# A change to a kernel

A Trainium2 kernel in raw Bass. Each change is traced through the code before it is run; then its result is given, and at the end why.

## The inputs

From the reference program:

~~~python
kernel_name = 'mk_flamingo_gated_d1_seqx_r4_583c89'
~~~

The reference program's inputs, by name, type and shape:

~~~text
x: float32 [16, 128, 1024]
ctx_4096: float32 [16, 128, 1024]
g_xattn: float32 [1]
g_ffn: float32 [1]
L0_xattn_Wq: float32 [512, 128]
L0_xattn_Wk: float32 [512, 128]
L0_xattn_Wv: float32 [512, 128]
L0_xattn_Wo: float32 [128, 512]
L0_xattn_bo: float32 [128]
L0_xattn_g: float32 [1, 128, 1]
L0_ffn_A: float32 [64, 16, 1024]
L0_ffn_B: float32 [64, 1024, 16]
L0_ffn_Wr: float32 [64, 1024]
~~~

## The kernel

This version passes the check below. Parts that the changes do not touch are left out, as marked.

~~~python
import concourse.bass as bass
from concourse import mybir
from contextlib import ExitStack
import math
def flamingo_layer(nc, x, ctx, g_xattn, g_ffn, Wq, Wk, Wv, Wo, bo, g, A, B, Wr, x2_dram, out):
    f32 = mybir.dt.float32
    f32r = mybir.dt.float32r
    i32 = mybir.dt.int32
    ALU = mybir.AluOpType
    ACT = mybir.ActivationFunctionType
    AX = mybir.AxisListType
    NB, C, N = x.shape
    HD = Wq.shape[0]
    DH = 64
    P = 128
    H = HD // DH
    CH = HD // P
    BK = N // P
    HF = N // 512
    E, R = A.shape[0], A.shape[1]
    KR = E * R
    LN_EPS = 1e-5
    MIN_SS = 1e-24
    MAGIC = 1597463007
    NEWTON = 3
    NCH = 2 + 3 * NEWTON
    NEG = -3.0e38
    def started(b):
        return not (isinstance(b, int) and b == 0)
    def wait_apart(eng, turns, *waits):
        for sem, value in waits:
# ... lines 32 to 47 left out
    def three_pass(psum, whi, wlo, mhi, mlo, start, stop):
        nc.tensor.matmul(psum, whi, mhi, start=start, stop=False)
        nc.tensor.matmul(psum, wlo, mhi, start=False, stop=False)
        return nc.tensor.matmul(psum, whi, mlo, start=False, stop=stop)
    outer = ExitStack()
    with outer:
        def const(name, shape, dt=f32):
            return outer.enter_context(nc.sbuf_tensor(name, shape, dt))
        def osem(name):
            return outer.enter_context(nc.semaphore(name))
        ident = const("ident", [P, P])
        ident_r = const("ident_r", [P, P], f32r)
        gates = const("gates", [P, 2])
        ps = outer.enter_context(nc.psum_tensor("ps", [P, 8, 512], f32))
        psK = ps[:, 0:2, :]
        psQ = ps[:, 2:4, :]
        psT = ps[:, 4:6, :]
        psX = ps[:, 6:8, :]
        with ExitStack() as ph:
            def sb(name, shape, dt=f32):
                return ph.enter_context(nc.sbuf_tensor(name, shape, dt))
            def sem(name):
                return ph.enter_context(nc.semaphore(name))
# ... lines 71 to 102 left out
            bn = sb("bn", [P, HF, 6])
# ... lines 104 to 117 left out
                sem("stats_step"), sem("var_step"), sem("nbias_done"), sem("xn_done"))
# ... lines 119 to 140 left out
            def _(sp):
                def load(dst, src, b, s):
                    sp.dma_start(dst, src[bass.ds(b, 1)].rearrange("o p n -> (o p) n")).then_inc(s, 16)
                load(ctx_in[:, :], ctx, 0, ctx_loaded)
                load(x_in[:, :], x, 0, x_loaded)
                load(x_res[:, :], x, 0, xres_loaded)
                sp.wait_ge(xn_done, 1)
                load(x_in[:, :], x, 1, x_loaded)
                def body(b, head, tail, late, ahead):
                    if late:
                        wait_apart(sp, sp_turns, (x2_done, b - 1))
                        sp.dma_start(x2_dram[bass.ds(b - 2, 1)].rearrange("o p n -> (o p) n"),
                                     x2[:, :]).then_inc(x2_stored, 16)
                        if tail:
                            load(x_res[:, :], x, b - 1, xres_loaded)
                    if ahead:
                        wait_apart(sp, sp_turns, (c_T, 2 * b + 2))
                        wait_apart(sp, sp_turns, (ctx_lo, b + 1))
                        load(ctx_in[:, :], ctx, b + 1, ctx_loaded)
# ... lines 160 to 191 left out
                def normalise(b, p):
                    pool.wait_ge(q_rec, 4 * b + p + 1)
                    v = qe[:, p % 2, :].rearrange("p (h d) -> p h d", d=DH)
                    w = qrec[:, p % 2, :].unsqueeze(2).broadcast_to([P, 2 * H, DH])
                    nc.gpsimd.tensor_tensor(v, v, w, ALU.mult).then_inc(q_norm, 1)
# ... lines 197 to 352 left out
            def _(dve):
# ... lines 354 to 356 left out
                NS = HF + 2
                def stats(b):
                    dve.wait_ge(x_loaded, 16 * (b + 1))
                    for h in range(HF):
                        nc.vector.bn_stats(bn[:, h, :], x_in[:, 512 * h:512 * h + 512]).then_inc(stats_step, 1)
                    wait_apart(dve, dve_turns, (stats_step, NS * b + HF), *([(nbias_done, b)] if started(b) else []))
                    nc.vector.bn_aggr(mv[:, :], bn[:, :, :].rearrange("p a b -> p (a b)")).then_inc(stats_step, 1)
                    dve.wait_ge(stats_step, NS * b + HF + 1)
                    nc.vector.tensor_scalar(var[:, :], mv[:, 1:2], LN_EPS, None, ALU.add).then_inc(stats_step, 1)
# ... lines 366 to 442 left out
                def gated(b, h):
                    dve.wait_ge(rn_mm, 2 * b + h + 1)
                    v = slice(512 * h, 512 * h + 512)
                    nc.vector.scalar_tensor_tensor(usb[:, v], osb[:, v], gcol[:, 0:1], psT[:, h, :],
                                                   ALU.mult, ALU.mult).then_inc(u_done, 1)
# ... lines 448 to 728 left out
        ffn_phase(nc, outer, ident, ident_r, gates, ps, started, wait_apart, rsqrt_step, three_pass, A, B, Wr, x2_dram, out)
def ffn_phase(nc, outer, ident, ident_r, gates, ps, started, wait_apart, rsqrt_step, three_pass, A, B, Wr, x2_dram, out):
    f32 = mybir.dt.float32
    f32r = mybir.dt.float32r
    ALU = mybir.AluOpType
    ACT = mybir.ActivationFunctionType
    AX = mybir.AxisListType
    NB, T, D = out.shape
    E, R = A.shape[0], A.shape[1]
    KR = E * R
    P = 128
    DC = D // P
    KC = KR // P
    EC = E // KC
    SCALING = 32.0 / R
    LN_EPS = 1e-5
    NEWTON, NCH = 3, 11
    NEG = -3.0e38
    ND = P // 16
    with ExitStack() as ph:
        def sb(name, shape, dt=f32):
            return ph.enter_context(nc.sbuf_tensor(name, shape, dt))
        def sem(name):
            return ph.enter_context(nc.semaphore(name))
        NSTG = 4
        stage = sb("stage", [P, NSTG, D])
        b_stage = sb("b_stage", [P, 2, D])
        wr_stage = sb("wr_stage", [E, D])
        aT = [sb("aT_hi", [P, DC, KR], f32r), sb("aT_lo", [P, DC, KR], f32r)]
        bT = [sb("bT_hi", [P, KC, D], f32r), sb("bT_lo", [P, KC, D], f32r)]
        wrT = [sb("wrT_hi", [P, DC, E], f32r), sb("wrT_lo", [P, DC, E], f32r)]
        gf = sb("gf", [P, 1])
        x2b = sb("x2b", [P, 2, D])
        y = sb("y", [P, D])
        yT = [sb("yT_hi", [P, DC, T], f32r), sb("yT_lo", [P, DC, T], f32r)]
        hg = sb("hg", [P, KR])
        hT = [sb("hT_hi", [P, KC, T], f32r), sb("hT_lo", [P, KC, T], f32r)]
        res = sb("res", [P, 2, D])
        bn = sb("bn2", [P, 2, 6])
        mv = sb("mv2", [P, 2])
        s1, y1, t1 = sb("s1", [P, 1]), sb("y1", [P, 1]), sb("t1", [P, 1])
        nb1 = sb("nb1", [P, 1])
# ... lines 771 to 780 left out
        st_loaded = [sem(f"st_loaded{n}") for n in range(NSTG)]
        wr_loaded = sem("wr_loaded")
        w_T, w_hi, w_lo, gf_done = sem("w2_T"), sem("w2_hi"), sem("w2_lo"), sem("gf_done")
        b_ready = sem("b_ready")
        x2_loaded = [sem("x2_loaded0"), sem("x2_loaded1")]
        out_stored = [sem("out_stored0"), sem("out_stored1")]
        stats_step, newton_step, nb_done, y_done = (
            sem("stats2_step"), sem("newton2_step"), sem("nb2_done"), sem("y_done"))
        y_T, y_hi, y_lo = sem("y_T"), sem("y_hi"), sem("y_lo")
        sc_mm, top_step, sc_exp = sem("sc_mm"), sem("top_step"), sem("sc_exp")
        h_mm, hg_done, h_T, h_hi, h_lo = (
            sem("h_mm"), sem("hg_done"), sem("h_T"), sem("h_hi"), sem("h_lo"))
        f_mm, res_done = sem("f_mm"), sem("res_done")
        psH, psF, psT, psS = ps[:, 0:2, :], ps[:, 2:4, :], ps[:, 4:6, :], ps[:, 6, 0:E]
        TB = 8
        TOP = 11
        a_rows = A.rearrange("(k e) r d -> k (e r) d", e=EC)
        b_rows = B.rearrange("(k e) (p d) r -> k p e (d r)", e=EC, d=ND)
        tasks = [("a", k) for k in range(KC)] + [("b", k) for k in range(KC)]
        block = ph.enter_context(nc.Block())
        @block.sync
        def _(sp):
            sp.dma_start(wr_stage[:, :], Wr).then_inc(wr_loaded, 16)
            for t, (kind, k) in enumerate(tasks):
                if t >= NSTG and tasks[t - NSTG][0] == "a":
                    sp.wait_ge(w_T, 2 * (t - NSTG) + 2)
                elif t >= NSTG:
                    sp.wait_ge(b_ready, tasks[t - NSTG][1] + 1)
                if kind == "a":
                    sp.dma_start(stage[:, t % NSTG, :], a_rows[k]).then_inc(st_loaded[t % NSTG], 16)
                else:
                    sp.dma_start(stage[:, t % NSTG, :].rearrange("p (e w) -> p e w", e=EC),
                                 b_rows[k]).then_inc(st_loaded[t % NSTG], 16)
            def load(b, half, value):
                sp.dma_start(x2b[:, half, :],
                             x2_dram[bass.ds(b, 1)].rearrange("o p n -> (o p) n")).then_inc(x2_loaded[half], 16)
            load(0, 0, 0)
            load(1, 1, 0)
            def pair(i, last):
                for half in range(2):
                    b = 2 * i + half
                    sp.wait_ge(res_done, 2 * b + 2)
                    sp.dma_start(out[bass.ds(b, 1)].rearrange("o p n -> (o p) n"),
                                 res[:, half, :]).then_inc(out_stored[half], 16)
                    if not last:
                        load(b + 2, half, 0)
            with sp.Fori(0, NB // 2 - 1) as i:
                pair(i, False)
            pair(NB // 2 - 1, True)
            for half in range(2):
                sp.wait_ge(out_stored[half], 16 * (NB // 2))
        def weight_part(part, kind, k, h, u):
            bank = ps[:, u % TB, :]
            if kind == "a":
                return (aT[part][:, 4 * h:4 * h + 4, k * P:k * P + P], bank.rearrange("p (n r) -> p n r", r=P))
            dst = bT[part][:, k, :].rearrange("p (q d) -> p q d", d=ND)[:, :, 4 * h:4 * h + 4]
            return dst, bank.rearrange("p (n q) -> p q n", q=P)
        @block.tensor
        def _(pe):
            for t, (kind, k) in enumerate(tasks):
                if kind == "a":
                    pe.wait_ge(st_loaded[t % NSTG], 16 * (t // NSTG + 1))
                else:
                    pe.wait_ge(b_ready, k + 1)
                for h in range(2):
                    u = 2 * t + h
                    if u >= TB:
                        pe.wait_ge(w_lo, u - TB + 1)
                    for n in range(4):
                        m = 4 * h + n
                        if kind == "a":
# ... lines 852 to 854 left out
                        last = nc.tensor.transpose(ps[:, u % TB, n * P:n * P + P], src, ident[:, :])
                    last.then_inc(w_T, 1)
            pe.wait_ge(wr_loaded, 16)
            u = 2 * len(tasks)
            pe.wait_ge(w_lo, u - TB + 1)
            for m in range(DC):
                last = nc.tensor.transpose(ps[:, u % TB, m * E:m * E + E], wr_stage[:, m * P:m * P + P],
                                           ident[0:E, 0:E])
            last.then_inc(w_T, 1)
            pe.wait_ge(w_lo, u + 1)
            def tr_y(b, before):
                pe.wait_ge(y_done, b + 1)
                for h in range(2):
                    if before is not None:
                        pe.wait_ge(h_lo, 2 * before + h + 1)
                    for n in range(4):
                        w = (4 * h + n) * P
                        last = nc.tensor.transpose(psT[:, h, n * P:n * P + P], y[:, w:w + P], ident[:, :])
                    last.then_inc(y_T, 1)
            def scores(b):
                pe.wait_ge(y_lo, 2 * b + 2)
                if started(b):
                    pe.wait_ge(top_step, TOP * (b - 1) + 1)
                for m in range(DC):
                    last = three_pass(psS, yT[0][:, m, :], yT[1][:, m, :], wrT[0][:, m, :], wrT[1][:, m, :],
                                      m == 0, m == DC - 1)
                last.then_inc(sc_mm, 1)
            def up(b, g):
                if started(b):
                    pe.wait_ge(hg_done, 2 * b - 2 + g + 1)
                v = slice(512 * g, 512 * g + 512)
                for m in range(DC):
                    last = three_pass(psH[:, g, :], yT[0][:, m, :], yT[1][:, m, :], aT[0][:, m, v], aT[1][:, m, v],
                                      m == 0, m == DC - 1)
                last.then_inc(h_mm, 1)
            def tr_h(b, g, nxt):
                pe.wait_ge(hg_done, 2 * b + g + 1)
                if nxt:
                    pe.wait_ge(y_lo, 2 * b + 2 + g + 1)
                elif not nxt:
                    pe.wait_ge(h_lo, 2 * b - 2 + g + 1)
                for n in range(4):
                    w = (4 * g + n) * P
                    last = nc.tensor.transpose(psT[:, g, n * P:n * P + P], hg[:, w:w + P], ident[:, :])
                last.then_inc(h_T, 1)
            def down(b, g):
                if started(b):
                    pe.wait_ge(res_done, 2 * b - 2 + g + 1)
                v = slice(512 * g, 512 * g + 512)
                for m in range(KC):
                    if g == 0 and m in (0, KC // 2):
                        pe.wait_ge(h_lo, 2 * b + 1 + m // (KC // 2))
                    last = three_pass(psF[:, g, :], hT[0][:, m, :], hT[1][:, m, :], bT[0][:, m, v], bT[1][:, m, v],
                                      m == 0, m == KC - 1)
                last.then_inc(f_mm, 1)
            tr_y(0, None)
            scores(0)
            def body(b, nxt):
                up(b, 0)
                up(b, 1)
                if nxt:
                    tr_y(b + 1, None if isinstance(b, int) and b == 0 else b - 1)
                tr_h(b, 0, nxt)
                tr_h(b, 1, nxt)
                if nxt:
                    scores(b + 1)
                down(b, 0)
                down(b, 1)
# ... lines 923 to 927 left out
        def _(act):
            nc.scalar.activation(gf[:, :], gates[:, 1:2], ACT.Copy, scale=SCALING).then_inc(gf_done, 1)
            for t, (kind, k) in enumerate(tasks):
                for h in range(2):
                    u = 2 * t + h
                    act.wait_ge(w_T, u + 1)
                    dst, src = weight_part(0, kind, k, h, u)
                    nc.scalar.activation(dst, src, ACT.Copy).then_inc(w_hi, 1)
            u = 2 * len(tasks)
            act.wait_ge(w_T, u + 1)
            nc.scalar.activation(wrT[0][:, :, :].rearrange("p a b -> p (a b)"), ps[:, u % TB, :],
                                 ACT.Copy).then_inc(w_hi, 1)
            def normalise(b, half):
                act.wait_ge(nb_done, b + 1)
                if started(b):
                    act.wait_ge(y_T, 2 * b)
                nc.scalar.activation(y[:, :], x2b[:, half, :], ACT.Identity, bias=nb1[:, 0:1],
                                     scale=y1[:, 0:1]).then_inc(y_done, 1)
            def hi_y(b):
                for h in range(2):
                    act.wait_ge(y_T, 2 * b + h + 1)
                    nc.scalar.activation(yT[0][:, 4 * h:4 * h + 4, :],
                                         psT[:, h, :].rearrange("p (n c) -> p n c", c=P),
                                         ACT.Copy).then_inc(y_hi, 1)
            def exp_scores(b):
                act.wait_ge(top_step, TOP * b + 3)
                nc.scalar.activation(ex[:, :], sc[:, :], ACT.Exp, bias=neg_top[:, 0:1]).then_inc(sc_exp, 1)
            def body(b, half, nxt):
                if nxt:
                    normalise(b + 1, 1 - half)
                    hi_y(b + 1)
                for g in range(2):
                    act.wait_ge(h_T, 2 * b + g + 1)
                    nc.scalar.activation(hT[0][:, 4 * g:4 * g + 4, :],
                                         psT[:, g, :].rearrange("p (n c) -> p n c", c=P),
                                         ACT.Copy).then_inc(h_hi, 1)
                if nxt:
                    exp_scores(b + 1)
            normalise(0, 0)
            hi_y(0)
            exp_scores(0)
            body(0, 0, True)
            with act.Fori(0, NB // 2 - 1) as i:
                body(2 * i + 1, 1, True)
                body(2 * i + 2, 0, True)
            body(NB - 1, 1, False)
        @block.vector
        def _(dve):
            def reorder(k):
                t = KC + k
                dve.wait_ge(st_loaded[t % NSTG], 16 * (t // NSTG + 1))
                if k >= 2:
                    dve.wait_ge(w_T, 2 * (t - 2) + 2)
                nc.vector.tensor_copy(b_stage[:, k % 2, :].rearrange("p (d e r) -> p e d r", e=EC, d=ND),
                                      stage[:, t % NSTG, :].rearrange("p (e d r) -> p e d r", e=EC, d=ND)
                                      ).then_inc(b_ready, 1)
            for t, (kind, k) in enumerate(tasks):
                if t + 1 >= KC and t + 1 < 2 * KC:
                    reorder(t + 1 - KC)
                for h in range(2):
                    u = 2 * t + h
                    dve.wait_ge(w_hi, u + 1)
                    dst, src = weight_part(1, kind, k, h, u)
                    hi, _ = weight_part(0, kind, k, h, u)
                    nc.vector.tensor_tensor(dst, src, hi.bitcast(f32), ALU.subtract).then_inc(w_lo, 1)
            u = 2 * len(tasks)
            dve.wait_ge(w_hi, u + 1)
            nc.vector.tensor_tensor(wrT[1][:, :, :].rearrange("p a b -> p (a b)"), ps[:, u % TB, :],
                                    wrT[0][:, :, :].rearrange("p a b -> p (a b)").bitcast(f32),
                                    ALU.subtract).then_inc(w_lo, 1)
            dve.wait_ge(gf_done, 1)
            NS = 4
            def stats(b, half, value):
                dve.wait_ge(x2_loaded[half], value)
                for h in range(2):
                    nc.vector.bn_stats(bn[:, h, :], x2b[:, half, 512 * h:512 * h + 512]).then_inc(stats_step, 1)
                wait_apart(dve, dve_turns, (stats_step, NS * b + 2), *([(y_done, b)] if started(b) else []))
                nc.vector.bn_aggr(mv[:, :], bn[:, :, :].rearrange("p a b -> p (a b)")).then_inc(stats_step, 1)
                dve.wait_ge(stats_step, NS * b + 3)
                nc.vector.tensor_scalar(s1[:, :], mv[:, 1:2], LN_EPS, None, ALU.add).then_inc(stats_step, 1)
                dve.wait_ge(stats_step, NS * b + 4)
                for k in range(NCH):
                    rsqrt_step(dve, k, y1[:, :], t1[:, :], s1[:, :], newton_step, NCH * b)
                dve.wait_ge(newton_step, NCH * (b + 1))
                nc.vector.scalar_tensor_tensor(nb1[:, :], mv[:, 0:1], -1.0, y1[:, :], ALU.mult,
                                               ALU.mult).then_inc(nb_done, 1)
            def lo_y(b):
                for h in range(2):
                    dve.wait_ge(y_hi, 2 * b + h + 1)
                    nc.vector.tensor_tensor(yT[1][:, 4 * h:4 * h + 4, :],
                                            psT[:, h, :].rearrange("p (n c) -> p n c", c=P),
                                            yT[0][:, 4 * h:4 * h + 4, :].bitcast(f32),
                                            ALU.subtract).then_inc(y_lo, 1)
            def route(b):
                step = [0]
                def link(ins, alone=False):
                    step[0] += 1
                    ins.then_inc(top_step, 1)
# ... lines 1026 to 1043 left out
            def gated(b, g):
                dve.wait_ge(h_mm, 2 * b + g + 1)
                if started(b):
                    dve.wait_ge(h_T, 2 * b)
                n = 512 // R
                nc.vector.tensor_tensor(hg[:, 512 * g:512 * g + 512].rearrange("p (e r) -> p e r", r=R),
                                        psH[:, g, :].rearrange("p (e r) -> p e r", r=R),
                                        gate[:, n * g:n * g + n].unsqueeze(2).broadcast_to([P, n, R]),
                                        ALU.mult).then_inc(hg_done, 1)
            def lo_h(b):
                for g in range(2):
                    dve.wait_ge(h_hi, 2 * b + g + 1)
                    nc.vector.tensor_tensor(hT[1][:, 4 * g:4 * g + 4, :],
                                            psT[:, g, :].rearrange("p (n c) -> p n c", c=P),
                                            hT[0][:, 4 * g:4 * g + 4, :].bitcast(f32),
                                            ALU.subtract).then_inc(h_lo, 1)
            def result(b, half, pairs):
                for g in range(2):
                    dve.wait_ge(f_mm, 2 * b + g + 1)
                    if g == 0 and started(pairs):
                        dve.wait_ge(out_stored[half], 16 * pairs)
                    v = slice(512 * g, 512 * g + 512)
                    nc.vector.scalar_tensor_tensor(res[:, half, v], psF[:, g, :], gf[:, 0:1], x2b[:, half, v],
                                                   ALU.mult, ALU.add).then_inc(res_done, 1)
            def body(b, half, pairs, nxt):
                if nxt:
                    loads = pairs + 1 + half
                    stats(b + 1, 1 - half, 16 * loads)
                gated(b, 0)
                gated(b, 1)
                if nxt:
                    lo_y(b + 1)
                lo_h(b)
                if nxt:
                    route(b + 1)
                result(b, half, pairs)
            stats(0, 0, 16)
            lo_y(0)
            route(0)
            body(0, 0, 0, True)
            body(1, 1, 0, True)
            with dve.Fori(1, NB // 2 - 1) as i:
                body(2 * i, 0, i, True)
                body(2 * i + 1, 1, i, True)
            body(NB - 2, 0, NB // 2 - 1, True)
            body(NB - 1, 1, NB // 2 - 1, False)
_INS = ["x", "ctx_4096", "g_xattn", "g_ffn", "L0_xattn_Wq", "L0_xattn_Wk", "L0_xattn_Wv", "L0_xattn_Wo",
        "L0_xattn_bo", "L0_xattn_g", "L0_ffn_A", "L0_ffn_B", "L0_ffn_Wr"]
def kernel(**inputs):
# ... lines 1093 to 1098 left out
    for name in _INS:
        a = _np.ascontiguousarray(inputs[name])
        arrays[f"in_{name}"] = a
        args.append(nc.dram_tensor(f"in_{name}", a.shape, _mybir.dt.from_np(a.dtype), kind="ExternalInput").ap())
    shape = tuple(inputs["x"].shape)
    scratch = nc.dram_tensor("x2_scratch", shape, _mybir.dt.float32, kind="Internal").ap()
    out = nc.dram_tensor("out_0", shape, _mybir.dt.float32, kind="ExternalOutput").ap()
# ... lines 1106 to 1109 left out
~~~

## The check

Each version is built for the chip and then run in the instruction-level simulator with its race detector on. The run must end, and the outputs must be finite and agree with the reference within bounds. A version can fail by a data race, a semaphore race, a deadlock, NaN or inf, wrong values, a read of memory that it has not written, or a refusal by the build. The simulator fills memory that was never written with NaN and refuses most reads of bytes that still belong to an earlier tile.

## Change 1, to the kernel above

~~~diff
--- before.py
+++ after.py
@@ -58,6 +58,8 @@
         ident = const("ident", [P, P])
         ident_r = const("ident_r", [P, P], f32r)
         gates = const("gates", [P, 2])
+        stage = const("stage", [P, 4, A.shape[2]])
+        st_loaded = [osem(f"st_loaded{n}") for n in range(4)]
         ps = outer.enter_context(nc.psum_tensor("ps", [P, 8, 512], f32))
         psK = ps[:, 0:2, :]
         psQ = ps[:, 2:4, :]
@@ -144,6 +146,8 @@
                 load(ctx_in[:, :], ctx, 0, ctx_loaded)
                 load(x_in[:, :], x, 0, x_loaded)
                 load(x_res[:, :], x, 0, xres_loaded)
+                for t in range(4):
+                    load_weight_rows(sp, t, A, B, stage, st_loaded, None, None)
                 sp.wait_ge(xn_done, 1)
                 load(x_in[:, :], x, 1, x_loaded)
                 def body(b, head, tail, late, ahead):
@@ -726,8 +730,29 @@
                         tr_k(b, 3, ("q", b, 1))
                         shift_q(b, 3)
                 run(pe, body)
-        ffn_phase(nc, outer, ident, ident_r, gates, ps, started, wait_apart, rsqrt_step, three_pass, A, B, Wr, x2_dram, out)
-def ffn_phase(nc, outer, ident, ident_r, gates, ps, started, wait_apart, rsqrt_step, three_pass, A, B, Wr, x2_dram, out):
+        ffn_phase(nc, ident, gates, ps, stage, st_loaded, started, wait_apart, rsqrt_step, three_pass, A, B, Wr,
+                  x2_dram, out)
+def load_weight_rows(sp, t, A, B, stage, st_loaded, b_ready, w_T):
+    E, R, D = A.shape
+    P = 128
+    EC, KC, ND = P // R, E * R // P, D // P
+    slots = len(st_loaded)
+    if t >= slots:
+        before = t - slots
+        if before < KC:
+            sp.wait_ge(w_T, 2 * before + 2)
+        else:
+            k = before - KC
+            sp.wait_ge(b_ready[k % 2], k // 2 + 1)
+    slot = stage[:, t % slots, :]
+    if t < KC:
+        sp.dma_start(slot, A.rearrange("(k e) r d -> k (e r) d", e=EC)[t]).then_inc(st_loaded[t % slots], 16)
+    else:
+        sp.dma_start(slot.rearrange("p (e w) -> p e w", e=EC),
+                     B.rearrange("(k e) (p d) r -> k p e (d r)", e=EC, d=ND)[t - KC]
+                     ).then_inc(st_loaded[t % slots], 16)
+def ffn_phase(nc, ident, gates, ps, stage, st_loaded, started, wait_apart, rsqrt_step, three_pass, A, B, Wr,
+              x2_dram, out):
     f32 = mybir.dt.float32
     f32r = mybir.dt.float32r
     ALU = mybir.AluOpType
@@ -744,26 +769,28 @@
     LN_EPS = 1e-5
     NEWTON, NCH = 3, 11
     NEG = -3.0e38
-    ND = P // 16
+    ND = D // P
+    SLOTS = 4
     with ExitStack() as ph:
         def sb(name, shape, dt=f32):
             return ph.enter_context(nc.sbuf_tensor(name, shape, dt))
         def sem(name):
             return ph.enter_context(nc.semaphore(name))
-        NSTG = 4
-        stage = sb("stage", [P, NSTG, D])
+        NSTG = len(st_loaded)
         b_stage = sb("b_stage", [P, 2, D])
         wr_stage = sb("wr_stage", [E, D])
         aT = [sb("aT_hi", [P, DC, KR], f32r), sb("aT_lo", [P, DC, KR], f32r)]
         bT = [sb("bT_hi", [P, KC, D], f32r), sb("bT_lo", [P, KC, D], f32r)]
-        wrT = [sb("wrT_hi", [P, DC, E], f32r), sb("wrT_lo", [P, DC, E], f32r)]
+        wrT = sb("wrT", [P, DC, E])
         gf = sb("gf", [P, 1])
-        x2b = sb("x2b", [P, 2, D])
+        x2_own = sb("x2_own", [P, 2, D])
+        x2b = [x2_own[:, 0, :], x2_own[:, 1, :], stage[:, 0, :], stage[:, 1, :]]
+        res = b_stage
         y = sb("y", [P, D])
+        yf = sb("yf", [P, DC, T])
         yT = [sb("yT_hi", [P, DC, T], f32r), sb("yT_lo", [P, DC, T], f32r)]
         hg = sb("hg", [P, KR])
         hT = [sb("hT_hi", [P, KC, T], f32r), sb("hT_lo", [P, KC, T], f32r)]
-        res = sb("res", [P, 2, D])
         bn = sb("bn2", [P, 2, 6])
         mv = sb("mv2", [P, 2])
         s1, y1, t1 = sb("s1", [P, 1]), sb("y1", [P, 1]), sb("t1", [P, 1])
@@ -778,148 +805,174 @@
         grec = sb("grec", [P, 1])
         gate = sb("gate", [P, E])
         dve_turns = sem("dve2_turns")
-        st_loaded = [sem(f"st_loaded{n}") for n in range(NSTG)]
-        wr_loaded = sem("wr_loaded")
+        wr_loaded, wr_T, wr_done = sem("wr_loaded"), sem("wr_T"), sem("wr_done")
         w_T, w_hi, w_lo, gf_done = sem("w2_T"), sem("w2_hi"), sem("w2_lo"), sem("gf_done")
-        b_ready = sem("b_ready")
-        x2_loaded = [sem("x2_loaded0"), sem("x2_loaded1")]
+        b_ready = [sem("b_ready0"), sem("b_ready1")]
+        x2_loaded = [sem(f"x2_loaded{n}") for n in range(SLOTS)]
         out_stored = [sem("out_stored0"), sem("out_stored1")]
         stats_step, newton_step, nb_done, y_done = (
             sem("stats2_step"), sem("newton2_step"), sem("nb2_done"), sem("y_done"))
-        y_T, y_hi, y_lo = sem("y_T"), sem("y_hi"), sem("y_lo")
+        y_T, y_full, y_hi, y_lo = sem("y_T"), sem("y_full"), sem("y_hi"), sem("y_lo")
         sc_mm, top_step, sc_exp = sem("sc_mm"), sem("top_step"), sem("sc_exp")
         h_mm, hg_done, h_T, h_hi, h_lo = (
             sem("h_mm"), sem("hg_done"), sem("h_T"), sem("h_hi"), sem("h_lo"))
         f_mm, res_done = sem("f_mm"), sem("res_done")
-        psH, psF, psT, psS = ps[:, 0:2, :], ps[:, 2:4, :], ps[:, 4:6, :], ps[:, 6, 0:E]
-        TB = 8
+        psH, psF, psY, psG, psS = ps[:, 0:2, :], ps[:, 2:4, :], ps[:, 4:6, :], ps[:, 6, :], ps[:, 7, 0:E]
         TOP = 11
-        a_rows = A.rearrange("(k e) r d -> k (e r) d", e=EC)
-        b_rows = B.rearrange("(k e) (p d) r -> k p e (d r)", e=EC, d=ND)
-        tasks = [("a", k) for k in range(KC)] + [("b", k) for k in range(KC)]
+        def bank_of(u):
+            return u % 4 if u < 2 * KC else (2, 3, 6)[(u - 2 * KC) % 3]
+        def weight_part(part, t, h):
+            bank = ps[:, bank_of(2 * t + h), :]
+            if t < KC:
+                return (aT[part][:, 4 * h:4 * h + 4, t * P:t * P + P], bank.rearrange("p (n r) -> p n r", r=P))
+            dst = bT[part][:, t - KC, :].rearrange("p (q d) -> p q d", d=ND)[:, :, 4 * h:4 * h + 4]
+            return dst, bank.rearrange("p (n q) -> p q n", q=P)
+        def reorder(copy, k):
+            return copy(b_stage[:, k % 2, :].rearrange("p (d e r) -> p e d r", e=EC, d=ND),
+                        stage[:, (KC + k) % NSTG, :].rearrange("p (e d r) -> p e d r", e=EC, d=ND)
+                        ).then_inc(b_ready[k % 2], 1)
         block = ph.enter_context(nc.Block())
         @block.sync
         def _(sp):
+            def load(b, slot):
+                sp.dma_start(x2b[slot],
+                             x2_dram[bass.ds(b, 1)].rearrange("o p n -> (o p) n")).then_inc(x2_loaded[slot], 16)
+            load(0, 0)
             sp.dma_start(wr_stage[:, :], Wr).then_inc(wr_loaded, 16)
-            for t, (kind, k) in enumerate(tasks):
-                if t >= NSTG and tasks[t - NSTG][0] == "a":
-                    sp.wait_ge(w_T, 2 * (t - NSTG) + 2)
-                elif t >= NSTG:
-                    sp.wait_ge(b_ready, tasks[t - NSTG][1] + 1)
-                if kind == "a":
-                    sp.dma_start(stage[:, t % NSTG, :], a_rows[k]).then_inc(st_loaded[t % NSTG], 16)
-                else:
-                    sp.dma_start(stage[:, t % NSTG, :].rearrange("p (e w) -> p e w", e=EC),
-                                 b_rows[k]).then_inc(st_loaded[t % NSTG], 16)
-            def load(b, half, value):
-                sp.dma_start(x2b[:, half, :],
-                             x2_dram[bass.ds(b, 1)].rearrange("o p n -> (o p) n")).then_inc(x2_loaded[half], 16)
-            load(0, 0, 0)
-            load(1, 1, 0)
-            def pair(i, last):
-                for half in range(2):
-                    b = 2 * i + half
+            for t in range(NSTG, 2 * KC):
+                load_weight_rows(sp, t, A, B, stage, st_loaded, b_ready, w_T)
+                if t == NSTG + 1:
+                    load(1, 1)
+            for slot in (2, 3):
+                k = KC - NSTG + slot - 2
+                sp.wait_ge(b_ready[k % 2], k // 2 + 1)
+                load(slot, slot)
+            def group(i, last):
+                for j in range(SLOTS):
+                    b = SLOTS * i + j
                     sp.wait_ge(res_done, 2 * b + 2)
                     sp.dma_start(out[bass.ds(b, 1)].rearrange("o p n -> (o p) n"),
-                                 res[:, half, :]).then_inc(out_stored[half], 16)
+                                 res[:, j % 2, :]).then_inc(out_stored[j % 2], 16)
                     if not last:
-                        load(b + 2, half, 0)
-            with sp.Fori(0, NB // 2 - 1) as i:
-                pair(i, False)
-            pair(NB // 2 - 1, True)
+                        load(b + SLOTS, j)
+            with sp.Fori(0, NB // SLOTS - 1) as i:
+                group(i, False)
+            group(NB // SLOTS - 1, True)
             for half in range(2):
                 sp.wait_ge(out_stored[half], 16 * (NB // 2))
-        def weight_part(part, kind, k, h, u):
-            bank = ps[:, u % TB, :]
-            if kind == "a":
-                return (aT[part][:, 4 * h:4 * h + 4, k * P:k * P + P], bank.rearrange("p (n r) -> p n r", r=P))
-            dst = bT[part][:, k, :].rearrange("p (q d) -> p q d", d=ND)[:, :, 4 * h:4 * h + 4]
-            return dst, bank.rearrange("p (n q) -> p q n", q=P)
+        @block.gpsimd
+        def _(pool):
+            for k in range(1, KC, 2):
+                t = KC + k
+                pool.wait_ge(st_loaded[t % NSTG], 16 * (t // NSTG + 1))
+                if k >= 2:
+                    pool.wait_ge(w_T, 2 * (t - 2) + 2)
+                reorder(nc.gpsimd.tensor_copy, k)
+            def lo_y(b):
+                for h in range(2):
+                    n = slice(4 * h, 4 * h + 4)
+                    pool.wait_ge(y_hi, 2 * b + h + 1)
+                    nc.gpsimd.tensor_tensor(yT[1][:, n, :], yf[:, n, :], yT[0][:, n, :].bitcast(f32),
+                                            ALU.subtract).then_inc(y_lo, 1)
+            lo_y(0)
+            with pool.Fori(1, NB) as b:
+                lo_y(b)
         @block.tensor
         def _(pe):
-            for t, (kind, k) in enumerate(tasks):
-                if kind == "a":
+            def weight(t):
+                if t < KC:
                     pe.wait_ge(st_loaded[t % NSTG], 16 * (t // NSTG + 1))
                 else:
-                    pe.wait_ge(b_ready, k + 1)
+                    k = t - KC
+                    pe.wait_ge(b_ready[k % 2], k // 2 + 1)
                 for h in range(2):
                     u = 2 * t + h
-                    if u >= TB:
-                        pe.wait_ge(w_lo, u - TB + 1)
+                    ahead = 4 if t < KC else min(3, u - 2 * KC + 1)
+                    if u >= ahead:
+                        pe.wait_ge(w_lo, u - ahead + 1)
                     for n in range(4):
                         m = 4 * h + n
-                        if kind == "a":
+                        if t < KC:
                             src = stage[:, t % NSTG, m * P:m * P + P]
                         else:
                             src = b_stage[:, k % 2, m * P:m * P + P]
-                        last = nc.tensor.transpose(ps[:, u % TB, n * P:n * P + P], src, ident[:, :])
+                        last = nc.tensor.transpose(ps[:, bank_of(u), n * P:n * P + P], src, ident[:, :])
                     last.then_inc(w_T, 1)
-            pe.wait_ge(wr_loaded, 16)
-            u = 2 * len(tasks)
-            pe.wait_ge(w_lo, u - TB + 1)
-            for m in range(DC):
-                last = nc.tensor.transpose(ps[:, u % TB, m * E:m * E + E], wr_stage[:, m * P:m * P + P],
-                                           ident[0:E, 0:E])
-            last.then_inc(w_T, 1)
-            pe.wait_ge(w_lo, u + 1)
-            def tr_y(b, before):
+            def tr_y(b):
                 pe.wait_ge(y_done, b + 1)
                 for h in range(2):
-                    if before is not None:
-                        pe.wait_ge(h_lo, 2 * before + h + 1)
+                    if started(b):
+                        pe.wait_ge(y_full, 2 * b - 2 + h + 1)
                     for n in range(4):
                         w = (4 * h + n) * P
-                        last = nc.tensor.transpose(psT[:, h, n * P:n * P + P], y[:, w:w + P], ident[:, :])
+                        last = nc.tensor.transpose(psY[:, h, n * P:n * P + P], y[:, w:w + P], ident[:, :])
                     last.then_inc(y_T, 1)
             def scores(b):
-                pe.wait_ge(y_lo, 2 * b + 2)
+                pe.wait_ge(y_full, 2 * b + 2)
                 if started(b):
                     pe.wait_ge(top_step, TOP * (b - 1) + 1)
                 for m in range(DC):
-                    last = three_pass(psS, yT[0][:, m, :], yT[1][:, m, :], wrT[0][:, m, :], wrT[1][:, m, :],
-                                      m == 0, m == DC - 1)
+                    last = nc.tensor.matmul(psS, yf[:, m, :], wrT[:, m, :], start=m == 0, stop=m == DC - 1)
                 last.then_inc(sc_mm, 1)
-            def up(b, g):
+            def up(b, g, chunks):
+                if g == 0 and chunks[0] == 0:
+                    pe.wait_ge(y_lo, 2 * b + 2)
                 if started(b):
                     pe.wait_ge(hg_done, 2 * b - 2 + g + 1)
                 v = slice(512 * g, 512 * g + 512)
-                for m in range(DC):
+                for m in chunks:
                     last = three_pass(psH[:, g, :], yT[0][:, m, :], yT[1][:, m, :], aT[0][:, m, v], aT[1][:, m, v],
                                       m == 0, m == DC - 1)
-                last.then_inc(h_mm, 1)
-            def tr_h(b, g, nxt):
+                if chunks[-1] == DC - 1:
+                    last.then_inc(h_mm, 1)
+            def tr_h(b, g):
                 pe.wait_ge(hg_done, 2 * b + g + 1)
-                if nxt:
-                    pe.wait_ge(y_lo, 2 * b + 2 + g + 1)
-                elif not nxt:
-                    pe.wait_ge(h_lo, 2 * b - 2 + g + 1)
+                if g == 1 or started(b):
+                    pe.wait_ge(h_lo, 2 * b + g)
+                else:
+                    pe.wait_ge(w_lo, 4 * KC)
                 for n in range(4):
                     w = (4 * g + n) * P
-                    last = nc.tensor.transpose(psT[:, g, n * P:n * P + P], hg[:, w:w + P], ident[:, :])
+                    last = nc.tensor.transpose(psG[:, n * P:n * P + P], hg[:, w:w + P], ident[:, :])
                 last.then_inc(h_T, 1)
-            def down(b, g):
+            def down(b):
+                for part in range(2):
+                    pe.wait_ge(h_lo, 2 * b + part + 1)
+                    for g in range(2):
+                        if part == 0 and started(b):
+                            pe.wait_ge(res_done, 2 * b - 2 + g + 1)
+                        v = slice(512 * g, 512 * g + 512)
+                        for m in range(KC // 2 * part, KC // 2 * (part + 1)):
+                            last = three_pass(psF[:, g, :], hT[0][:, m, :], hT[1][:, m, :], bT[0][:, m, v],
+                                              bT[1][:, m, v], m == 0, m == KC - 1)
+                        if part == 1:
+                            last.then_inc(f_mm, 1)
+            def body(b, nxt):
                 if started(b):
-                    pe.wait_ge(res_done, 2 * b - 2 + g + 1)
-                v = slice(512 * g, 512 * g + 512)
-                for m in range(KC):
-                    if g == 0 and m in (0, KC // 2):
-                        pe.wait_ge(h_lo, 2 * b + 1 + m // (KC // 2))
-                    last = three_pass(psF[:, g, :], hT[0][:, m, :], hT[1][:, m, :], bT[0][:, m, v], bT[1][:, m, v],
-                                      m == 0, m == KC - 1)
-                last.then_inc(f_mm, 1)
-            tr_y(0, None)
-            scores(0)
-            def body(b, nxt):
-                up(b, 0)
-                up(b, 1)
+                    up(b, 0, range(DC))
                 if nxt:
-                    tr_y(b + 1, None if isinstance(b, int) and b == 0 else b - 1)
-                tr_h(b, 0, nxt)
-                tr_h(b, 1, nxt)
+                    tr_y(b + 1)
+                tr_h(b, 0)
+                if started(b):
+                    up(b, 1, range(DC))
                 if nxt:
                     scores(b + 1)
-                down(b, 0)
-                down(b, 1)
+                tr_h(b, 1)
+                down(b)
+            for t in range(KC):
+                weight(t)
+                if t == 1:
+                    pe.wait_ge(wr_loaded, 16)
+                    for m in range(DC):
+                        last = nc.tensor.transpose(ps[:, 7, m * E:m * E + E], wr_stage[:, m * P:m * P + P],
+                                                   ident[0:E, 0:E])
+                    last.then_inc(wr_T, 1)
+            tr_y(0)
+            pe.wait_ge(wr_done, 1)
+            scores(0)
+            for k in range(KC):
+                weight(KC + k)
+                up(0, 2 * k // KC, range(2 * k % KC, 2 * k % KC + 2))
             body(0, True)
             with pe.Fori(1, NB - 1) as b:
                 body(b, True)
@@ -927,80 +980,92 @@
         @block.scalar
         def _(act):
             nc.scalar.activation(gf[:, :], gates[:, 1:2], ACT.Copy, scale=SCALING).then_inc(gf_done, 1)
-            for t, (kind, k) in enumerate(tasks):
+            def hi_weight(t):
                 for h in range(2):
-                    u = 2 * t + h
-                    act.wait_ge(w_T, u + 1)
-                    dst, src = weight_part(0, kind, k, h, u)
+                    act.wait_ge(w_T, 2 * t + h + 1)
+                    dst, src = weight_part(0, t, h)
                     nc.scalar.activation(dst, src, ACT.Copy).then_inc(w_hi, 1)
-            u = 2 * len(tasks)
-            act.wait_ge(w_T, u + 1)
-            nc.scalar.activation(wrT[0][:, :, :].rearrange("p a b -> p (a b)"), ps[:, u % TB, :],
-                                 ACT.Copy).then_inc(w_hi, 1)
-            def normalise(b, half):
+            def normalise(b, slot):
                 act.wait_ge(nb_done, b + 1)
                 if started(b):
                     act.wait_ge(y_T, 2 * b)
-                nc.scalar.activation(y[:, :], x2b[:, half, :], ACT.Identity, bias=nb1[:, 0:1],
+                nc.scalar.activation(y[:, :], x2b[slot], ACT.Identity, bias=nb1[:, 0:1],
                                      scale=y1[:, 0:1]).then_inc(y_done, 1)
-            def hi_y(b):
+            def full_y(b):
+                if started(b):
+                    act.wait_ge(sc_mm, b)
+                    act.wait_ge(y_lo, 2 * b)
                 for h in range(2):
                     act.wait_ge(y_T, 2 * b + h + 1)
-                    nc.scalar.activation(yT[0][:, 4 * h:4 * h + 4, :],
-                                         psT[:, h, :].rearrange("p (n c) -> p n c", c=P),
-                                         ACT.Copy).then_inc(y_hi, 1)
+                    nc.scalar.activation(yf[:, 4 * h:4 * h + 4, :],
+                                         psY[:, h, :].rearrange("p (n c) -> p n c", c=P),
+                                         ACT.Copy).then_inc(y_full, 1)
+            def hi_y(b):
+                act.wait_ge(y_full, 2 * b + 2)
+                if started(b):
+                    act.wait_ge(h_mm, 2 * b)
+                for h in range(2):
+                    n = slice(4 * h, 4 * h + 4)
+                    nc.scalar.activation(yT[0][:, n, :], yf[:, n, :], ACT.Copy).then_inc(y_hi, 1)
+            def hi_h(b, g):
+                act.wait_ge(h_T, 2 * b + g + 1)
+                nc.scalar.activation(hT[0][:, 4 * g:4 * g + 4, :], psG.rearrange("p (n c) -> p n c", c=P),
+                                     ACT.Copy).then_inc(h_hi, 1)
             def exp_scores(b):
                 act.wait_ge(top_step, TOP * b + 3)
                 nc.scalar.activation(ex[:, :], sc[:, :], ACT.Exp, bias=neg_top[:, 0:1]).then_inc(sc_exp, 1)
-            def body(b, half, nxt):
+            def body(b, slot, nxt, nxt2):
                 if nxt:
-                    normalise(b + 1, 1 - half)
+                    full_y(b + 1)
+                hi_h(b, 0)
+                hi_h(b, 1)
+                if nxt:
                     hi_y(b + 1)
-                for g in range(2):
-                    act.wait_ge(h_T, 2 * b + g + 1)
-                    nc.scalar.activation(hT[0][:, 4 * g:4 * g + 4, :],
-                                         psT[:, g, :].rearrange("p (n c) -> p n c", c=P),
-                                         ACT.Copy).then_inc(h_hi, 1)
-                if nxt:
                     exp_scores(b + 1)
-            normalise(0, 0)
+                if nxt2:
+                    normalise(b + 2, (slot + 2) % SLOTS)
+            for t in range(KC):
+                hi_weight(t)
+                if t == 2:
+                    act.wait_ge(wr_T, 1)
+                    nc.scalar.activation(wrT[:, :, :].rearrange("p a b -> p (a b)"), ps[:, 7, :],
+                                         ACT.Copy).then_inc(wr_done, 1)
+                if t == 5:
+                    normalise(0, 0)
+            full_y(0)
             hi_y(0)
+            hi_weight(KC)
             exp_scores(0)
-            body(0, 0, True)
-            with act.Fori(0, NB // 2 - 1) as i:
-                body(2 * i + 1, 1, True)
-                body(2 * i + 2, 0, True)
-            body(NB - 1, 1, False)
+            for k in range(1, KC):
+                hi_weight(KC + k)
+                if k == 4:
+                    normalise(1, 1)
+            for b in range(SLOTS):
+                body(b, b, True, True)
+            with act.Fori(1, NB // SLOTS - 1) as i:
+                for j in range(SLOTS):
+                    body(SLOTS * i + j, j, True, True)
+            for j in range(SLOTS):
+                body(NB - SLOTS + j, j, j < SLOTS - 1, j < SLOTS - 2)
         @block.vector
         def _(dve):
-            def reorder(k):
+            def lo_weight(t):
+                for h in range(2):
+                    dve.wait_ge(w_hi, 2 * t + h + 1)
+                    dst, src = weight_part(1, t, h)
+                    hi, _ = weight_part(0, t, h)
+                    nc.vector.tensor_tensor(dst, src, hi.bitcast(f32), ALU.subtract).then_inc(w_lo, 1)
+            def reorder_even(k):
                 t = KC + k
                 dve.wait_ge(st_loaded[t % NSTG], 16 * (t // NSTG + 1))
                 if k >= 2:
                     dve.wait_ge(w_T, 2 * (t - 2) + 2)
-                nc.vector.tensor_copy(b_stage[:, k % 2, :].rearrange("p (d e r) -> p e d r", e=EC, d=ND),
-                                      stage[:, t % NSTG, :].rearrange("p (e d r) -> p e d r", e=EC, d=ND)
-                                      ).then_inc(b_ready, 1)
-            for t, (kind, k) in enumerate(tasks):
-                if t + 1 >= KC and t + 1 < 2 * KC:
-                    reorder(t + 1 - KC)
+                reorder(nc.vector.tensor_copy, k)
+            NS = 4
+            def stats(b, slot, uses):
+                dve.wait_ge(x2_loaded[slot], 16 * (uses + 1))
                 for h in range(2):
-                    u = 2 * t + h
-                    dve.wait_ge(w_hi, u + 1)
-                    dst, src = weight_part(1, kind, k, h, u)
-                    hi, _ = weight_part(0, kind, k, h, u)
-                    nc.vector.tensor_tensor(dst, src, hi.bitcast(f32), ALU.subtract).then_inc(w_lo, 1)
-            u = 2 * len(tasks)
-            dve.wait_ge(w_hi, u + 1)
-            nc.vector.tensor_tensor(wrT[1][:, :, :].rearrange("p a b -> p (a b)"), ps[:, u % TB, :],
-                                    wrT[0][:, :, :].rearrange("p a b -> p (a b)").bitcast(f32),
-                                    ALU.subtract).then_inc(w_lo, 1)
-            dve.wait_ge(gf_done, 1)
-            NS = 4
-            def stats(b, half, value):
-                dve.wait_ge(x2_loaded[half], value)
-                for h in range(2):
-                    nc.vector.bn_stats(bn[:, h, :], x2b[:, half, 512 * h:512 * h + 512]).then_inc(stats_step, 1)
+                    nc.vector.bn_stats(bn[:, h, :], x2b[slot][:, 512 * h:512 * h + 512]).then_inc(stats_step, 1)
                 wait_apart(dve, dve_turns, (stats_step, NS * b + 2), *([(y_done, b)] if started(b) else []))
                 nc.vector.bn_aggr(mv[:, :], bn[:, :, :].rearrange("p a b -> p (a b)")).then_inc(stats_step, 1)
                 dve.wait_ge(stats_step, NS * b + 3)
@@ -1011,13 +1076,6 @@
                 dve.wait_ge(newton_step, NCH * (b + 1))
                 nc.vector.scalar_tensor_tensor(nb1[:, :], mv[:, 0:1], -1.0, y1[:, :], ALU.mult,
                                                ALU.mult).then_inc(nb_done, 1)
-            def lo_y(b):
-                for h in range(2):
-                    dve.wait_ge(y_hi, 2 * b + h + 1)
-                    nc.vector.tensor_tensor(yT[1][:, 4 * h:4 * h + 4, :],
-                                            psT[:, h, :].rearrange("p (n c) -> p n c", c=P),
-                                            yT[0][:, 4 * h:4 * h + 4, :].bitcast(f32),
-                                            ALU.subtract).then_inc(y_lo, 1)
             def route(b):
                 step = [0]
                 def link(ins, alone=False):
@@ -1044,49 +1102,57 @@
             def gated(b, g):
                 dve.wait_ge(h_mm, 2 * b + g + 1)
                 if started(b):
-                    dve.wait_ge(h_T, 2 * b)
+                    dve.wait_ge(h_T, 2 * b - 1 + g)
                 n = 512 // R
                 nc.vector.tensor_tensor(hg[:, 512 * g:512 * g + 512].rearrange("p (e r) -> p e r", r=R),
                                         psH[:, g, :].rearrange("p (e r) -> p e r", r=R),
                                         gate[:, n * g:n * g + n].unsqueeze(2).broadcast_to([P, n, R]),
                                         ALU.mult).then_inc(hg_done, 1)
-            def lo_h(b):
-                for g in range(2):
-                    dve.wait_ge(h_hi, 2 * b + g + 1)
-                    nc.vector.tensor_tensor(hT[1][:, 4 * g:4 * g + 4, :],
-                                            psT[:, g, :].rearrange("p (n c) -> p n c", c=P),
-                                            hT[0][:, 4 * g:4 * g + 4, :].bitcast(f32),
-                                            ALU.subtract).then_inc(h_lo, 1)
-            def result(b, half, pairs):
+            def lo_h(b, g):
+                dve.wait_ge(h_hi, 2 * b + g + 1)
+                nc.vector.tensor_tensor(hT[1][:, 4 * g:4 * g + 4, :], psG.rearrange("p (n c) -> p n c", c=P),
+                                        hT[0][:, 4 * g:4 * g + 4, :].bitcast(f32),
+                                        ALU.subtract).then_inc(h_lo, 1)
+            def result(b, slot, stores):
                 for g in range(2):
                     dve.wait_ge(f_mm, 2 * b + g + 1)
-                    if g == 0 and started(pairs):
-                        dve.wait_ge(out_stored[half], 16 * pairs)
+                    if g == 0 and started(stores):
+                        dve.wait_ge(out_stored[slot % 2], 16 * stores)
                     v = slice(512 * g, 512 * g + 512)
-                    nc.vector.scalar_tensor_tensor(res[:, half, v], psF[:, g, :], gf[:, 0:1], x2b[:, half, v],
+                    nc.vector.scalar_tensor_tensor(res[:, slot % 2, v], psF[:, g, :], gf[:, 0:1], x2b[slot][:, v],
                                                    ALU.mult, ALU.add).then_inc(res_done, 1)
-            def body(b, half, pairs, nxt):
-                if nxt:
-                    loads = pairs + 1 + half
-                    stats(b + 1, 1 - half, 16 * loads)
+            def body(i, slot, nxt, nxt2):
+                b = SLOTS * i + slot
                 gated(b, 0)
+                lo_h(b, 0)
+                if nxt2:
+                    stats(b + 2, (slot + 2) % SLOTS, i + (slot + 2) // SLOTS)
                 gated(b, 1)
-                if nxt:
-                    lo_y(b + 1)
-                lo_h(b)
+                lo_h(b, 1)
                 if nxt:
                     route(b + 1)
-                result(b, half, pairs)
-            stats(0, 0, 16)
-            lo_y(0)
+                result(b, slot, 2 * i + slot // 2)
+            dve.wait_ge(gf_done, 1)
+            for t in range(KC):
+                lo_weight(t)
+                if t == 3:
+                    stats(0, 0, 0)
+                if t == KC - 2:
+                    reorder_even(0)
             route(0)
-            body(0, 0, 0, True)
-            body(1, 1, 0, True)
-            with dve.Fori(1, NB // 2 - 1) as i:
-                body(2 * i, 0, i, True)
-                body(2 * i + 1, 1, i, True)
-            body(NB - 2, 0, NB // 2 - 1, True)
-            body(NB - 1, 1, NB // 2 - 1, False)
+            for k in range(KC):
+                if k % 2 == 1 and k + 1 < KC:
+                    reorder_even(k + 1)
+                lo_weight(KC + k)
+                if k == 1:
+                    stats(1, 1, 0)
+            for j in range(SLOTS):
+                body(0, j, True, True)
+            with dve.Fori(1, NB // SLOTS - 1) as i:
+                for j in range(SLOTS):
+                    body(i, j, True, True)
+            for j in range(SLOTS):
+                body(NB // SLOTS - 1, j, j < SLOTS - 1, j < SLOTS - 2)
 _INS = ["x", "ctx_4096", "g_xattn", "g_ffn", "L0_xattn_Wq", "L0_xattn_Wk", "L0_xattn_Wv", "L0_xattn_Wo",
         "L0_xattn_bo", "L0_xattn_g", "L0_ffn_A", "L0_ffn_B", "L0_ffn_Wr"]
 def kernel(**inputs):
~~~

### Trace

1. Hunks, in order.
- `stage` [P,4,D] and `st_loaded[0..3]` move to the outer scope.
- Phase-1 SP loads tasks 0..3 into `stage`.
- New `load_weight_rows`.
- Buffers: `wrT` and `yf` in f32; `x2b` has four slots, 2 and 3 being `stage[:,0]` and `stage[:,1]`; `res = b_stage`.
- Semaphores: `b_ready[2]`, `x2_loaded[4]`, `wr_T`, `wr_done`, `y_full`. Banks: psH 0-1, psF 2-3, psY 4-5, psG 6, psS 7; `bank_of`.
- SP reordered. A new GpSimd block runs the odd reorders and `lo_y`.
- PE, ACT and DVE get new prologues and bodies.

2. Shapes. `ND` was 8, so D=1024 and DC=8. psH has two banks, so KR=1024 and KC=8. `m*E` over 8 chunks fills bank 7, so E=64. Phase 1 gains 16 KiB per partition; its buffers are left out, so no total can be formed. Phase 2 per partition: stage 16, b_stage 8, wr_stage 4, aT 64, bT 64, wrT 2, x2_own 8, y 4, yf 4, yT 8, hg 4, hT 8 = 194 KiB. The old list, with wrT 4, res 8 and no yf, gave 200, so space shrinks.

3. Stage reuse. Task t=4..11 waits for `w_T >= 2*before+2`, the transposes of task t-4. Task t=12..15 waits for `b_ready[k%2] >= k//2+1` with k=0..3, the reorder that read that slot. Slot 2 of x2b is stage 0, last read by reorder k=4 (t=12). SP computes k=8-4+0=4 and waits for `b_ready[0] >= 3`, which covers k=0,2,4. Slot 3 gives k=5 and `b_ready[1] >= 3`. Each `st_loaded[n]` has one DMA in flight at a time. Closed.

4. Weight banks. Part A uses u%4 and waits for `w_lo >= u-3`. Part B: u=16 on bank 2 waits 16, u=17 on bank 3 waits 16, u=18 on bank 6 waits 16, u=19 on bank 2 waits 17, which is the lo of u=16. u=31 on bank 2 waits 29, the lo of u=28, also bank 2. `up(0,0,..)` writes bank 0 after `weight(8)` saw `w_lo >= 16`. `tr_h(0,0)` waits for `w_lo >= 32` before bank 6 and before `down(0)`. Bank 7: the wr transposes are copied out, and `wr_done` precedes `scores(0)`. `res` writes into `b_stage` follow `f_mm`, which follows those reads. No clash.

5. Does the prologue deadlock? DVE `route(0)` needs `scores(0)`, which needs `full_y(0)`, after `tr_y(0)` and `normalise(0,0)` (ACT t=5, after `stats(0)` at DVE t=3). `reorder_even(0)` needs task 8's load, gated by `w_T >= 10`. PE `weight(8)` then runs, ACT runs `hi_weight(8)` and then `exp_scores(0)`, and route ends. PE's `up(0,..)` needs `y_lo >= 2` from Pool. Pool first does all odd reorders, and k=3 waits for `w_T >= 2*(11-2)+2 = 20`, the transposes of `weight(9)`.

6. Follow that. PE order is `weight(8)`, `up(0,0,range(0,2))`, `weight(9)`. The first `up` has `g == 0 and chunks[0] == 0`, so it runs `pe.wait_ge(y_lo, 2)`. Only `lo_y` on Pool increments `y_lo`; the DVE copy is removed by the diff. Pool order is reorder k=1, k=3, k=5, k=7, then `lo_y(0)`.
- k=1, t=9: waits for `st_loaded[1] >= 48`. SP loads t=9 after `w_T >= 12`. Met; `b_ready[1]`=1.
- k=3, t=11: `st_loaded[3] >= 48` needs `w_T >= 16`, which is met. Then `pool.wait_ge(w_T, 20)`.
- `w_T` counts two per `weight`: 16 after tasks 0..7 and 18 after `weight(8)`. The wr transposes now increment `wr_T`, so they add nothing.
- PE stops at `y_lo >= 2` with `w_T`=18. Pool stops at `w_T >= 20` with `y_lo`=0.
Each wait is a program-order wait on its own sequencer, placed before the instruction the other engine needs. No schedule breaks the cycle, so the deadlock is certain.

7. Is anything met before the stall? Accesses up to that point:
- ACT `normalise(0,0)` reads x2b[0] behind `nb_done`, which follows `x2_loaded[0] >= 16`.
- `full_y(0)` reads psY behind `y_T`. `hi_y(0)` reads `yf` behind `y_full >= 2`, a same-engine wait that is present.
- `scores(0)` reads `yf` behind `y_full >= 2` and `wrT` behind `wr_done`. A plain f32 matmul is new in `scores`; the Trainium skill's "TensorE: Matmul & The Clock Gate" names fp32 as a weight input dtype, only without fast weight load.
- `wrT` copy reads all 512 columns of bank 7, all written by eight transposes of 64 columns on 128 partitions.
- `tr_y(0)` writes banks 4-5, which no weight uses now.
- ACT's hi and DVE's lo read one bank in turn through `w_hi`.
- Pool reorder k=1 writes `b_stage[:,1]` first; both operands are SBUF. Pool's `lo_y` reads `yf` and `yT[0]` in SBUF, so GpSimd touches no PSUM. It writes an f32r tile; whether Pool may do that, the Trainium skill does not say.
- ACT after `exp_scores(0)` stalls at `hi_weight(9)` on `w_T >= 19`. DVE does `lo_weight(8)`, then `reorder_even(2)` with `w_T >= 18`, which is met and covers the read of `b_stage[:,0]` by `weight(8)`, then stalls at `lo_weight(9)`.
- SP loads t=12 and t=13 behind `b_ready[0] >= 1` and `b_ready[1] >= 1`, t=14 behind `b_ready[0] >= 2`, then stalls at t=15.
No unordered access appears here. The body of `route` and the phase-1 blocks are left out.

8. Steady state, briefly, not reached. ACT `hi_h(b,0)` overwrites hT[0] behind `h_T`, and `tr_h(b,0)` follows `down(b-1)` in PE order; the skill's "PSUM — Partial Sum Buffer" states matmuls complete in program order. `down` interleaves groups in banks 2 and 3, which are separate banks. `route(b+1)` rewrites `gate` after `gated(b,1)` on DVE; those waits sit in left-out lines. `load(b+SLOTS, j)` follows `res_done >= 2b+2`, after the last read of that slot.

9. Weighing. The PE–Pool cycle of step 6 holds on every schedule and lies early in the FFN prologue. Only a build refusal (phase-1 space with 16 KiB more, the f32r write on Pool, semaphore count) could come before it, and no printed line shows one. The forecast is a deadlock with PE waiting on `y_lo >= 2` and Pool on `w_T >= 20`.

Verdict before the run: it deadlocks (chance of passing: 2 in 100).

### Result

The version deadlocked.

~~~text
DeadlockException: Deadlock detected!
simulate(): machine quiescent with 30 timeline(s) still parked — deadlock:
  core 0 I-2609: parked on SemWait { wait: SyncWait { sync_type: semaphore, id: 174, ant_name: Some("b_ready1"), wait_mode: sem_ge_imm, wait_value: Some(2), wait_reg: None }, receive_overhead_ns: 0 }
  core 0 I-2713: parked on SemWait { wait: SyncWait { sync_type: semaphore, id: 169, ant_name: Some("w2_T"), wait_mode: sem_ge_imm, wait_value: Some(20), wait_reg: None }, receive_overhead_ns: 35 }
  core 0 I-2867: parked on SemWait { wait: SyncWait { sync_type: semaphore, id: 188, ant_name: Some("y_lo"), wait_mode: sem_ge_imm, wait_value: Some(2), wait_reg: None }, receive_overhead_ns: 29 }
  core 0 I-3408: parked on SemWait { wait: SyncWait { sync_type: semaphore, id: 169, ant_name: Some("w2_T"), wait_mode: sem_ge_imm, wait_value: Some(19), wait_reg: None }, receive_overhead_ns: 8 }
[cut]
~~~

## Trying a fix

Step 6 of the trace already found this cycle. PE I-2867 is parked on `y_lo` 2 and Pool I-2713 on `w2_T` 20; ACT's 19 and SP's `b_ready1` 2 follow from it. Pool must run `lo_y(0)` between reorders 1 and 3. The message is cut.

~~~diff
--- before.py
+++ after.py
@@ -863,5 +863,5 @@
         @block.gpsimd
         def _(pool):
-            for k in range(1, KC, 2):
+            def reorder_odd(k):
                 t = KC + k
                 pool.wait_ge(st_loaded[t % NSTG], 16 * (t // NSTG + 1))
@@ -875,5 +875,8 @@
                     nc.gpsimd.tensor_tensor(yT[1][:, n, :], yf[:, n, :], yT[0][:, n, :].bitcast(f32),
                                             ALU.subtract).then_inc(y_lo, 1)
+            reorder_odd(1)
             lo_y(0)
+            for k in range(3, KC, 2):
+                reorder_odd(k)
             with pool.Fori(1, NB) as b:
                 lo_y(b)
~~~

`lo_y(0)` needs only `y_hi`, which ACT raises before `hi_weight(KC)`, so `y_lo` reaches 2, PE runs `weight(9)`, and `w_T` reaches 20 for reorder 3. Reorder 1 stays first and needs only task 9's load. Every wait value and total stays as it was. The four-slot steady state has never run; its printed waits trace clean, which leaves mainly left-out lines and the Pool arithmetic as risks. Chance of passing: 86 in 100.

The patched version passed the check.

The run confirms that the deadlock is gone and that the four-slot body agrees with the reference in the simulator; the patched version was not run on a chip. The patch cures the fault and gives up nothing: reorder 3 had to follow `y_lo` 2 through `weight(9)` anyway. "Pool must run `lo_y(0)` between reorders 1 and 3" is too strong: it has to precede reorder 3 only, and ahead of reorder 1 would serve too.

## Why change 1 failed

The rule comes from the code: a `wait_ge` holds back what follows it in its engine's stream, so an increment never comes if a wait ahead of it in its own stream needs, directly or through other engines, an instruction that stands behind a wait for that same increment. Before the change `lo_y` ran on DVE and every weight transpose preceded `up`, so no reorder could wait for a transpose that stood behind `up`. A chip would hang too (not run): the Trainium skill's "Debugging Trainium Hangs" lists unsatisfiable semaphore waits as a cause of hangs.

The trace in hindsight. Step 6 decided it, with the right cause, and step 7's stalls match the waits on `w2_T` 19 and `b_ready1` 2. Step 2's old total of 200 KiB recounts, with `x2b` at 8. Step 2 inferred D, KR and E from the code, not from printed shapes; steps 7 and 8 rested on left-out `route` and phase-1 lines. The first run settles the build doubts of step 9 (phase-1 space, Pool's f32r write, semaphore count): the kernel built. The patched version leaves step 8's accesses unchanged and passed; that settles them in the simulator only.

To carry over. When work is moved to another engine's stream or streams are interleaved anew, list for each wait whose place or producer has changed the waits that its producer engine must pass first, and check by count whether any of them needs, directly or through other engines, an instruction that stands behind that wait.
